# A change to a kernel

A Trainium2 kernel in Tile. Each change is traced through the code before it is run; then its result is given, and at the end why.

## The inputs

The reference program's inputs, by name, type and shape:

~~~text
L0_attn_x: float32 [8, 512, 256]
L0_attn_norm1_w: float32 [256]
L0_attn_norm2_w: float32 [256]
L0_attn_in_proj_w: float32 [1280, 256]
L0_attn_out_proj_w: float32 [256, 256]
L0_attn_fc_w: float32 [1024, 256]
L0_attn_proj_w: float32 [256, 1024]
L0_ffn_gate_w: float32 [8, 256]
L0_ffn_gate_b: float32 [8]
L0_ffn_w1: float32 [8, 256, 1024]
L0_ffn_b1: float32 [8, 1024]
L0_ffn_w3: float32 [8, 256, 1024]
L0_ffn_b3: float32 [8, 1024]
L0_ffn_w2: float32 [8, 512, 256]
L0_ffn_b2: float32 [8, 256]
L0_ffn_sw1: float32 [256, 1024]
L0_ffn_sb1: float32 [1024]
L0_ffn_sw3: float32 [256, 1024]
L0_ffn_sb3: float32 [1024]
L0_ffn_sw2: float32 [512, 256]
L0_ffn_sb2: float32 [256]
L1_attn_Wq: float32 [256, 1024]
L1_attn_Wk: float32 [256, 1024]
L1_attn_Wv: float32 [256, 512]
L1_attn_Wa: float32 [256, 8]
L1_attn_Wb: float32 [256, 8]
L1_attn_Wg: float32 [256, 512]
L1_attn_Wo: float32 [512, 256]
L1_attn_A_log: float32 [8]
L1_attn_dt_bias: float32 [8]
L1_attn_conv_q: float32 [1024, 4]
L1_attn_conv_k: float32 [1024, 4]
L1_attn_conv_v: float32 [512, 4]
L1_attn_o_norm_w: float32 [64]
L1_ffn_Wg: float32 [256, 1]
L1_ffn_Wq: float32 [256, 256]
L1_ffn_Wk: float32 [256, 256]
L1_ffn_Wv: float32 [256, 256]
L1_ffn_Wo: float32 [256, 256]
~~~

## The kernel

This version passes the check below. Parts that the changes do not touch are left out, as marked.

~~~python
import math
from contextlib import ExitStack
import numpy as np
import concourse.bacc as bacc
import concourse.bass as bass
import concourse.tile as tile
from concourse import mybir
from concourse.bass_utils import run_bass_kernel_spmd
from concourse._compat import with_exitstack
from concourse.masks import make_identity
F32 = mybir.dt.float32
R32 = mybir.dt.float32r
U32 = mybir.dt.uint32
# ... lines 14 to 17 left out
PSUM = bass.MemoryType.PSUM
DRAM = bass.MemoryType.DRAM
P = 128
B, T, D = 8, 512, 256
NT = T // P
DK = D // P
RES = 1.0 / math.sqrt(2.0)
E, I2 = 8, 1024
ALPHA, LIMIT = 1.702, 7.0
SLOTS = 256
# ... lines 28 to 31 left out
TILES = (2 * B * T - E) // SLOTS + E
# ... lines 33 to 38 left out
class Pair:
    def __init__(self, pool, shape, name, **kw):
        tag = kw.pop("tag", name)
        self.hi = pool.tile(shape, R32, name=f"{name}_hi", tag=f"{tag}_hi", **kw)
        self.lo = pool.tile(shape, R32, name=f"{name}_lo", tag=f"{tag}_lo", **kw)
    def __getitem__(self, key):
        p = object.__new__(Pair)
        p.hi, p.lo = self.hi[key], self.lo[key]
        return p
@with_exitstack
def block(ctx: ExitStack, tc: tile.TileContext, a: dict, out: bass.AP, parts="ABCD"):
    nc = tc.nc
    V, S, G, TE = nc.vector, nc.scalar, nc.gpsimd, nc.tensor
    const = ctx.enter_context(tc.tile_pool(name="const", bufs=1))
    def cst(shape, name):
        return const.tile(shape, F32, name=name, tag=name)
    ident = cst([P, P], "ident")
    make_identity(nc, ident)
    eps5 = cst([P, 1], "eps5")
    G.memset(eps5, 1e-5)
    eps6 = cst([P, 1], "eps6")
    G.memset(eps6, 1e-6)
    epsf = cst([P, 1], "epsf")
    G.memset(epsf, float(np.finfo(np.float32).eps))
    one = cst([P, 1], "one")
    G.memset(one, 1.0)
    def affine(ap, pattern, base, cm, op=ALU.is_ge, fill=0.0):
        G.affine_select(out=ap, in_=ap, pattern=pattern, compare_op=op, fill=fill, base=base, channel_multiplier=cm)
    def f32(ap):
        return ap.bitcast(F32)
    def products(ps, terms):
        n = 3 * len(terms)
        i = 0
        for l, r in terms:
            for x, y in ((l.hi, r.hi), (l.hi, r.lo), (l.lo, r.hi)):
                TE.matmul(ps, x, y, start=i == 0, stop=i == n - 1)
                i += 1
    def moments(pool, x, n):
        st = pool.tile([P, NT, 6], F32, name=f"st{n}", tag="st")
        mv = pool.tile([P, NT, 2], F32, name=f"mv{n}", tag="mv")
        for t in range(NT):
            V.bn_stats(st[:, t, :], x[:, t, :])
            V.bn_aggr(mv[:, t, :], st[:, t, :])
        return mv
    def seq(ap):
        return ap.rearrange("(t p) d -> p t d", p=P)
    def rows(ap):
        return ap.rearrange("(c p) f -> p c f", p=P)
    dram = ctx.enter_context(tc.tile_pool(name="dram", bufs=1, space=DRAM))
    x1 = [dram.tile([T, D], F32, name=f"x1_{b}") for b in range(B)]
    zs = [dram.tile([SLOTS, D], F32, name=f"zs{n}") for n in range(B * T // SLOTS)]
# ... lines 90 to 249 stand in the diff
    free = [cst([P, E], f"free{n}") for n in range(2)]
    first_slot = cst([P, E], "first_slot")
    G.iota(first_slot, [[CAP, E]], base=0, channel_multiplier=0, allow_small_or_imprecise_dtypes=True)
    V.tensor_copy(free[0], first_slot)
    back = cst([P, E], "back")
    G.iota(back, [[-1, E]], base=E, channel_multiplier=0, allow_small_or_imprecise_dtypes=True)
    gate_w = cst([P, DK, 32], "gate_w")
    nc.scalar.dma_start(gate_w, rows(a["gate_w"]))
    gate_b = cst([P, E], "gate_b")
# ... lines 259 to 261 left out
    affine(below, [[1, P]], -1, -1)
    ones = cst([P, P], "ones")
    G.memset(ones, 1.0)
    def scatter(index, src):
# ... lines 266 to 295 stand in the diff
            return sm.tile([P, n, E], F32, name=f"{tag}{b}", tag=tag)
        sc, bi, pick, s = s3("sc"), s3("bi"), s3("pick"), s3("s")
        top = sm.tile([P, NT], F32, name=f"top{b}", tag="top")
# ... lines 299 to 304 stand in the diff
        V.tensor_add(bi, sc, bc(gate_b, 1, NT))
        for n in range(2):
            o = hot[n][:, b]
            V.tensor_reduce(top, bi, AX.X, ALU.max)
            V.tensor_tensor(pick, bi, bc(top, 2, E), ALU.is_equal)
            V.tensor_mul(pick, pick, bc(back, 1, NT))
            V.tensor_reduce(top, pick, AX.X, ALU.max)
            V.tensor_tensor(o, bc(back, 1, NT), bc(top, 2, E), ALU.is_equal)
            if n == 0:
                V.scalar_tensor_tensor(bi, o, -3e38, bi, ALU.mult, ALU.add)
            V.tensor_mul(pick, o, sc)
            V.tensor_reduce(weight[n][:, b], pick, AX.X, ALU.add)
        own, past = s3("own", NT + 1), s3("past", NT + 1)
        V.memset(own[:, NT], 0.0)
        V.memset(past[:, 0], 0.0)
# ... lines 320 to 325 stand in the diff
        old, new = free[b % 2], free[(b + 1) % 2]
        V.tensor_add(s, ps[:, 0:NT], bc(old, 1, NT))
        V.tensor_add(new, ps[:, NT], old)
        for n in range(2):
            V.tensor_mul(pick, s, hot[n][:, b])
            V.tensor_reduce(slot[n][:, b], pick, AX.X, ALU.add)
            index = sm.tile([P, NT], U32, name=f"index{b}_{n}", tag=f"index{n}")
# ... lines 333 to 354 stand in the diff
        upto = sm.tile([P, E], F32, name="upto", tag="upto")
        V.tensor_tensor_scan(upto, count, count, 0.0, ALU.add, ALU.bypass)
# ... lines 357 to 363 stand in the diff
            h = hot[c].rearrange("p b t e -> p (b t) e")
            V.tensor_mul(pick, h, bc(shift, 1, B * NT))
            V.tensor_reduce(add, pick, AX.X, ALU.add)
            V.tensor_add(add, add, slot[c].rearrange("p b t -> p (b t)"))
# ... lines 368 to 376 stand in the diff
        V.tensor_scalar(which[:, 0], which[:, 0], E - 1.0, None, ALU.min)
        V.tensor_scalar(which[:, 2], done[:, :, E - 1], -1.0, 1.0, ALU.mult, ALU.add)
        V.tensor_mul(done, done, bc(count[0:1], 1, TILES))
        V.tensor_reduce(which[:, 1], done, AX.X, ALU.add)
        V.tensor_sub(which[:, 1], num[:, :, 0], which[:, 1])
        V.tensor_mul(which[:, 1], which[:, 1], which[:, 2])
        V.tensor_scalar(which[:, 2], which[:, 0], float(CAP), None, ALU.mult)
        V.scalar_tensor_tensor(which[:, 1], which[:, 1], float(SLOTS), which[:, 2], ALU.mult, ALU.add)
# ... lines 385 to 390 stand in the diff
            ring = cx.enter_context(tc.tile_pool(name="b_ring", bufs=2))
            tk = cx.enter_context(tc.tile_pool(name="b_tk", bufs=2))
            p1 = cx.enter_context(tc.tile_pool(name="b_p1", bufs=3, space=PSUM))
            po = cx.enter_context(tc.tile_pool(name="b_po", bufs=2, space=PSUM))
            M = SLOTS // P
            NF = I2 // 2 // P
            PIECE = WCOLS // 5
            ORDER = (2, 3, 0, 1, 4)
            class Weights:
                def __init__(self, pool, nm, src, b2, bufs=1):
# ... lines 401 to 405 left out
                    for n in ORDER:
                        self.raw[n] = ring.tile([P, PIECE], F32, name=f"raw{nm}_{n}", tag="raw", bufs=5)
                        nc.sync.dma_start(self.raw[n], src[:, n * PIECE : (n + 1) * PIECE])
                    self.parts = [Pair(pool, [P, PIECE], f"w{nm}_{n}", tag=f"w{n}") for n in range(5)]
                def split(self, n):
                    w = self.parts[n]
                    if n % 2:
                        S.copy(w.hi, self.raw[n])
                    else:
                        V.tensor_copy(w.hi, self.raw[n])
                    (V if n == 4 else G).tensor_sub(w.lo, self.raw[n], f32(w.hi))
                def inner(self, m, k, f):
                    return self.parts[2 * m + k][:, f * P : (f + 1) * P]
                def outer(self, f):
                    return self.parts[4][:, f * D : (f + 1) * D]
            class Unit:
# ... lines 422 to 425 left out
                def turn(self):
                    self.xT = xT = Pair(tk, [P, DK, SLOTS], f"xT{self.nm}", tag="xT")
                    pt = po.tile([P, DK, SLOTS], F32, name=f"pt{self.nm}", tag="po")
                    for c in range(DK):
                        for t in range(M):
                            TE.transpose(pt[:, c, t * P : (t + 1) * P], self.x[:, t, c * P : (c + 1) * P], ident)
                    S.copy(xT.hi, pt)
                    V.tensor_sub(xT.lo, pt, f32(xT.hi))
                def inner(self):
                    nm, w, xT = self.nm, self.w, self.xT
                    self.h = h = Pair(tk, [P, NF, SLOTS], f"h{nm}", tag="h")
                    for f in range(0, NF, 2):
# ... lines 438 to 457 left out
                        V.tensor_sub(h.lo[:, f : f + 2], g, f32(h.hi[:, f : f + 2]))
                        yield
                def outer(self):
                    nm, w, h = self.nm, self.w, self.h
                    y = tk.tile([P, M, D], F32, name=f"y{nm}", tag="y")
                    ps = po.tile([P, M, D], F32, name=f"py{nm}", tag="po")
                    for t in range(M):
                        products(ps[:, t], [(h[:, f, t * P : (t + 1) * P], w.outer(f)) for f in range(NF)])
                    V.scalar_tensor_tensor(y, ps, 1.0 / ALPHA, bc(w.b2, 1, M), ALU.mult, ALU.add)
                    nc.scalar.dma_start(seq(self.dst), y)
# ... lines 468 to 475 stand in the diff
                    u = Unit(nm, zs[n], ys[n])
                    u.w = shared
                    return u
                e = nc.sync.value_load(table[0:1, 0, n : n + 1], min_val=0, max_val=E - 1)
                at = nc.sync.value_load(table[0:1, 1, n : n + 1], min_val=0, max_val=E * CAP - SLOTS)
                u = Unit(nm, slots[bass.ds(at, SLOTS), :], ye[n * SLOTS : (n + 1) * SLOTS, :])
                u.w = Weights(ring, nm, a["expert"][bass.ds(e, 1)].rearrange("e p c -> p (e c)"), a["b2"][bass.ds(e, 1)].rearrange("e d -> (e d)").partition_broadcast(P), 4)
                return u
            AHEAD = 3
            U = {}
            def split(n, parts):
# ... lines 487 to 513 stand in the diff
        y = tk.tile([P, NT, D], F32, name=f"ysh{b}", tag="ysh")
        m = SLOTS // P
        for n in range(T // SLOTS):
            nc.sync.dma_start(y[:, n * m : (n + 1) * m, :], seq(ys[b * T // SLOTS + n]))
        G.tensor_add(x, x, y)
        for t in range(NT):
            for n in range(2):
                g = tk.tile([P, D], F32, name=f"got{b}_{t}_{n}", tag="got", bufs=8)
                i = b * NT + t
                G.indirect_dma_start(g, None, ye, bass.IndirectOffsetOnAxis(ap=row[n][:, i : i + 1], axis=0))
# ... lines 524 to 533 left out
    dec = cst([P, 3, B, NT, H1], "dec")
# ... lines 535 to 548 left out
    def decayed(b, t, what, ld, at, bufs, lds=2):
# ... lines 550 to 557 left out
    def load_keys(b, t, src, tag, ld, bufs=2, n=H1):
# ... lines 559 to 561 left out
    def gram_operands(b, t, ld, at, bufs, lds=2):
# ... lines 563 to 574 left out
    def substitute_(b, at, engine, tags=("A", "W")):
# ... lines 576 to 590 left out
    def projections(row):
        with ExitStack() as cx:
            wp = cx.enter_context(tc.tile_pool(name="c_w", bufs=1))
# ... lines 594 to 598 left out
            with tc.tile_pool(name="c_raw", bufs=2) as rp:
                for dst, n in ((wk, "gWk"), (wv, "gWv"), (wq, "gWq"), (wg, "gWg"), (wab, "gWab")):
                    for c in range(DK):
                        raw = rp.tile([P, dst.hi.shape[-1]], F32, name=f"raw{n}{c}", tag="raw")
# ... lines 603 to 615 left out
            pick = wp.tile([P, 4, 32], F32, name="pick")
# ... lines 617 to 619 left out
            sm = cx.enter_context(tc.tile_pool(name="c_sm", bufs=2))
            tk = cx.enter_context(tc.tile_pool(name="c_tk", bufs=2))
            ch = cx.enter_context(tc.tile_pool(name="c_ch", bufs=3))
# ... lines 623 to 651 left out
                ps = po.tile([P, 3, BG, NT, H1], F32, name=f"pdec{n}", tag="po")
# ... lines 653 to 656 left out
                pt = po.tile([P, P], F32, name=f"pal{n}", tag="po")
# ... lines 658 to 675 left out
                    return pm.tile(shape, F32, name=name, tag="pm")
# ... lines 677 to 690 left out
            def prepare(b):
                x = combine(b, row, tk)
                nc.sync.dma_start(seq(x2[b]), x)
                mv = moments(sm, x, f"c{b}")
                rs = sm.tile([P, NT], F32, name=f"crs{b}", tag="crs")
                S.activation(rs, mv[:, :, 1], AF.Sqrt, bias=eps5)
                V.reciprocal(rs, rs)
                z = tk.tile([P, NT, D], F32, name=f"cz{b}", tag="z")
                for t in range(NT):
                    V.tensor_scalar(z[:, t, :], x[:, t, :], mv[:, t, 0:1], rs[:, t : t + 1], ALU.subtract, ALU.mult)
                XT[b] = xT = Pair(tk, [P, DK, T], f"cxT{b}", tag="xT", bufs=3)
                for c in range(DK):
                    pt = pm.tile([P, T], F32, name=f"cpt{b}_{c}", tag="pm")
                    for t in range(NT):
                        TE.transpose(pt[:, t * P : (t + 1) * P], z[:, t, c * P : (c + 1) * P], ident)
                    S.copy(xT.hi[:, c], pt)
                    V.tensor_sub(xT.lo[:, c], pt, f32(xT.hi[:, c]))
            def project(b):
                xT = XT.pop(b)
                ps = po.tile([32, T], F32, name=f"pab{b}", tag="po")
# ... lines 711 to 714 left out
                    pab = po.tile([P, NT, 32], F32, name=f"pabt{b}", tag="po")
# ... lines 716 to 721 left out
                ss = pn.tile([P, T], F32, name=f"pss{b}", tag="pn")
# ... lines 723 to 727 left out
                    ps = pm.tile([P, T], F32, name=f"pc{b}_{at}_{n}", tag="pm")
# ... lines 729 to 754 left out
                    ps = pm.tile([P, H1, VD], F32, name=f"pg{b}_{t}", tag="pm")
# ... lines 756 to 775 left out
                    pt = pm.tile([P, NT, 4, 32], F32, name=f"psst{b}", tag="pm")
# ... lines 777 to 798 left out
        mv = sm.tile([P, 2], F32, name=f"smv{b}_{t}", tag="smv")
        V.bn_stats(st, x)
        V.bn_aggr(mv, st)
        rs = sm.tile([P, 1], F32, name=f"srs{b}_{t}", tag="srs")
# ... lines 803 to 807 left out
        V.scalar_tensor_tensor(tmp, z, 1.0, gate_row, ALU.mult, ALU.mult, accum_out=logit[:, b, t : t + 1])
# ... lines 809 to 817 left out
        ps = pp.tile([BG * NT, P], F32, name=f"pgates{n}", tag="pp")
# ... lines 819 to 827 left out
            lo = wp.tile([P, NT, H1, 64], F32, name="lo")
# ... lines 829 to 836 left out
                return pp.tile(shape, F32, name=name, tag="pp")
# ... lines 838 to 1011 left out
            def go(*gens):
                for g in gens:
                    next(g, None)
# ... lines 1015 to 1087 left out
    def chosen_attention(load_x):
        with ExitStack() as cx:
# ... lines 1090 to 1092 left out
            sm = cx.enter_context(tc.tile_pool(name="d_sm", bufs=3))
            tk = cx.enter_context(tc.tile_pool(name="d_tk", bufs=2))
            pp = cx.enter_context(tc.tile_pool(name="d_pp", bufs=2, space=PSUM))
            px = cx.enter_context(tc.tile_pool(name="d_px", bufs=4, space=PSUM))
            pv = cx.enter_context(tc.tile_pool(name="d_pv", bufs=2, space=PSUM))
# ... lines 1098 to 1119 left out
                row = tk.tile([P, T], F32, name=f"row{b}", tag="row", bufs=1)
# ... lines 1121 to 1139 left out
                place_ = sm.tile([P, NT], U32, name=f"place{b}", tag="place")
# ... lines 1141 to 1155 left out
                pt = pp.tile([P, DK, C1], F32, name=f"pcz{b}", tag="pp")
# ... lines 1157 to 1163 left out
                    ps = pp.tile([P, 2, C1], F32, name=f"pqk{b}_{n}", tag="pp")
# ... lines 1165 to 1174 left out
                ps = pp.tile([P, NS, D], F32, name=f"pv{b}", tag="pp")
# ... lines 1176 to 1193 left out
                    pt = pp.tile([H2, P], F32, name=f"pmx{b}_{s}", tag="pp")
# ... lines 1195 to 1202 left out
            def attend(b):
# ... lines 1204 to 1206 left out
                po = None
                for g in range(4):
                    if g % 2 == 0:
                        po = pv.tile([P, 2, C1], F32, name=f"po{b}_{g}", tag="pv")
# ... lines 1211 to 1236 left out
                    pt = pp.tile([P, H2, 32], F32, name=f"pto{b}_{s}", tag="pp")
# ... lines 1238 to 1242 left out
                pt = pp.tile([P, DK, C1], F32, name=f"pto{b}", tag="pp")
# ... lines 1244 to 1250 left out
                ps = pp.tile([P, NS, D], F32, name=f"pwo{b}", tag="pp")
# ... lines 1252 to 1280 left out
            for i, (f, start, steps) in enumerate(plan):
                for b in range(B):
                    for n in steps:
                        turns.setdefault(start + 8 * b + n, []).append((i, f, b))
            gens = {}
            for turn in sorted(turns):
                for _, f, b in sorted(turns[turn], key=lambda s: s[0]):
                    if (f, b) not in gens:
                        gens[f, b] = f(b)
                    next(gens[f, b])
                if turn == -21:
                    open_gates(1, sm, pp)
                    for dst, n in ((wq, "mWq"), (wk, "mWk"), (wv, "mWv"), (wo, "mWo")):
# ... lines 1294 to 1301 stand in the diff
            tk = cx.enter_context(tc.tile_pool(name="a_tk", bufs=2))
            pm = cx.enter_context(tc.tile_pool(name="a_pm", bufs=6, space=PSUM))
# ... lines 1304 to 1317 stand in the diff
                x = combine(b, row, tk)
                nc.sync.dma_start(seq(out[b]), x)
        return
    if "C" in parts:
        if "B" not in parts:
            def combine(b, row, tk):
                x = tk.tile([P, NT, D], F32, name=f"x{b}", tag="x")
# ... lines 1325 to 1331 stand in the diff
        if "C" not in parts:
            with ExitStack() as cx:
                sm = cx.enter_context(tc.tile_pool(name="t_sm", bufs=2))
                for b in range(B):
                    for t in range(NT):
                        x = sm.tile([P, D], F32, name=f"tx{b}{t}", tag="x")
                        nc.sync.dma_start(x, a["x"][b, t * P : (t + 1) * P, :])
                        for _ in score(b, t, x, sm, sm):
                            pass
                with tc.tile_pool(name="t_pp", bufs=2, space=PSUM) as pp:
                    open_gates(0, sm, pp)
        with tc.manual_schedule(engines={mybir.EngineType.PE, mybir.EngineType.DVE, mybir.EngineType.Activation, mybir.EngineType.SP}):
          chosen_attention(lambda b, x: nc.sync.dma_start(x, seq(x3[b] if "C" in parts else a["x"][b])))
    else:
        with tc.tile_pool(name="c_x", bufs=2) as tk:
# ... lines 1347 to 1350 left out
def layout(i):
# ... lines 1352 to 1354 left out
    def split(w):
        return np.concatenate([w[..., ::2], w[..., 1::2]], -1)
# ... lines 1357 to 1386 left out
~~~

## The check

Each version is built for the chip and then run in the instruction-level simulator with its race detector on. The run must end, and the outputs must be finite and agree with the reference within bounds. A version can fail by a data race, a semaphore race, a deadlock, NaN or inf, wrong values, a read of memory that it has not written, or a refusal by the build. The simulator fills memory that was never written with NaN and refuses most reads of bytes that still belong to an earlier tile. Tile gives a tile its slot at its first write; tiles of one tag take their slots in the order in which the code first writes them, while other ready work may be reordered; a deadlock over slots is found when the kernel is built. The race detector takes semaphore waits and drains, with what follows from them, as order. Queue order serves between TensorE's matmuls and transposes, except in the row-tile case below; on another engine it does not order a compute instruction's write after an earlier compute instruction's read, whatever the distance. It also counts as data races, when nothing orders them, two engines on one PSUM bank and 32-partition quadrant, reads included; two matmuls from different row tiles of one tiling mode into one bank and quadrant; and two Pool instructions in which different Q7 cores both read or both write the same 16 partitions, the cores being counted from each operand's start partition. A wait on an engine's compute instruction covers its earlier compute instructions. Most reads of SBUF or PSUM bytes last written under another tensor's name are refused, padding included.

## Change 1, to the kernel above

~~~diff
--- before.py
+++ after.py
@@ -90,160 +90,6 @@
     ys = [dram.tile([SLOTS, D], F32, name=f"ys{n}") for n in range(B * T // SLOTS)]
     slots = dram.tile([E * CAP, D], F32, name="slots")
     ye = dram.tile([TILES * SLOTS, D], F32, name="ye")
-    def first_block():
-        with ExitStack() as cx:
-            wp = cx.enter_context(tc.tile_pool(name="a_w", bufs=1))
-            win = Pair(wp, [P, 5, DK, D], "win")
-            wout = Pair(wp, [P, DK, D], "wout")
-            fc = Pair(wp, [P, 4, DK, D], "fc")
-            pj = Pair(wp, [P, 8, D], "pj")
-            nw = wp.tile([P, 2, DK], F32, name="nw")
-            nc.scalar.dma_start(nw, a["norm_w"])
-            with tc.tile_pool(name="a_raw", bufs=3) as rp:
-                def prepare(dst, src, norm):
-                    raw = rp.tile([P, DK, D], F32, name="raw", tag="raw")
-                    nc.sync.dma_start(raw, src)
-                    if norm is not None:
-                        for c in range(DK):
-                            S.activation(raw[:, c, :], raw[:, c, :], AF.Copy, scale=nw[:, norm, c : c + 1])
-                    V.tensor_copy(dst.hi, raw)
-                    G.tensor_sub(dst.lo, raw, f32(dst.hi))
-                for n in range(5):
-                    prepare(win[:, n], rows(a["in_proj"][:, n * D : (n + 1) * D]), 0)
-                prepare(wout, rows(a["out_proj"]), None)
-                for n in range(4):
-                    prepare(fc[:, n], rows(a["fc"][:, n * D : (n + 1) * D]), 1)
-                for n in range(4):
-                    prepare(pj[:, 2 * n : 2 * n + 2], rows(a["proj"][n * D : (n + 1) * D, :]), None)
-            heads = wp.tile([P, P], F32, name="heads")
-            G.memset(heads, 1.0 / 16)
-            hv = heads.rearrange("p (h c) -> p h c", c=16)
-            affine(hv, [[-16, 8], [0, 16]], 0, 1)
-            affine(hv, [[16, 8], [0, 16]], 15, -1)
-            first = [wp.tile([P, T], F32, name=f"first{n}") for n in range(2)]
-            for f in first:
-                G.memset(f, 0.0)
-            sm = cx.enter_context(tc.tile_pool(name="a_sm", bufs=3))
-            tk = cx.enter_context(tc.tile_pool(name="a_tk", bufs=2))
-            ch = cx.enter_context(tc.tile_pool(name="a_ch", bufs=2))
-            big = cx.enter_context(tc.tile_pool(name="a_big", bufs=1))
-            pm = cx.enter_context(tc.tile_pool(name="a_pm", bufs=6, space=PSUM))
-            po = cx.enter_context(tc.tile_pool(name="a_po", bufs=2, space=PSUM))
-            def turn(src, n):
-                dst = Pair(tk, [P, DK, T], f"hT{n}", tag="hT")
-                for c in range(DK):
-                    pt = pm.tile([P, T], F32, name=f"pt{n}_{c}", tag="pm")
-                    for t in range(NT):
-                        TE.transpose(pt[:, t * P : (t + 1) * P], src[:, t, c * P : (c + 1) * P], ident)
-                    S.copy(dst.hi[:, c], pt)
-                    V.tensor_sub(dst.lo[:, c], pt, f32(dst.hi[:, c]))
-                return dst
-            X, Z, H, Y = {}, {}, {}, {}
-            def start(b):
-                X[b] = x = tk.tile([P, NT, D], F32, name=f"x{b}", tag="x", bufs=3)
-                nc.sync.dma_start(x, seq(a["x"][b]))
-                mv = moments(sm, x, f"a{b}")
-                rs = sm.tile([P, 2, NT], F32, name=f"rs{b}", tag="rs")
-                V.tensor_scalar(rs[:, 0, :], mv[:, :, 1], 1e-5, None, ALU.add)
-                V.scalar_tensor_tensor(rs[:, 1, :], rs[:, 0, :], 1e-6, mv[:, :, 1], ALU.mult, ALU.add)
-                S.activation(rs, rs, AF.Sqrt)
-                V.reciprocal(rs, rs)
-                Z[b] = z = tk.tile([P, NT, D], F32, name=f"z{b}", tag="z")
-                h = tk.tile([P, NT, D], F32, name=f"h{b}", tag="h")
-                for t in range(NT):
-                    V.tensor_scalar(h[:, t, :], x[:, t, :], mv[:, t, 0:1], rs[:, 1, t : t + 1], ALU.subtract, ALU.mult)
-                    V.tensor_scalar(z[:, t, :], x[:, t, :], mv[:, t, 0:1], rs[:, 0, t : t + 1], ALU.subtract, ALU.mult)
-                H[b] = h
-            def mix(b):
-                hT = turn(H.pop(b), f"a{b}")
-                Y[b] = y = Pair(ch, [P, DK, T], f"y{b}", tag="y")
-                for c in range(DK):
-                    def project(which):
-                        ps = pm.tile([P, T], F32, name=f"pp{b}_{c}_{which}", tag="pm")
-                        products(ps, [(win[:, which, k, c * P : (c + 1) * P], hT[:, k]) for k in range(DK)])
-                        return ps
-                    def chan(tag):
-                        return ch.tile([P, T], F32, name=f"{tag}{b}_{c}", tag=tag)
-                    qp = project(0)
-                    q, r = chan("q"), chan("r")
-                    S.activation(r, qp, AF.Square)
-                    S.copy(q, qp)
-                    ap_ = project(3)
-                    dec = chan("a")
-                    S.activation(dec, ap_, AF.Tanh, scale=0.5, bias=one)
-                    V.tensor_scalar(dec, dec, 0.5, 0.5, ALU.mult, ALU.add)
-                    V.tensor_scalar(dec, dec, 0.6, 0.9995, ALU.max, ALU.min)
-                    kp = project(1)
-                    u = chan("k")
-                    S.activation(u, kp, AF.Tanh)
-                    vp = project(2)
-                    v = chan("v")
-                    S.copy(v, vp)
-                    G.tensor_mul(u, u, v)
-                    ms = pm.tile([P, T], F32, name=f"ms{b}_{c}", tag="pm")
-                    TE.matmul(ms, heads, r, start=True, stop=True)
-                    gp = project(4)
-                    g = chan("g")
-                    S.activation(g, gp, AF.Tanh, scale=0.5)
-                    S.activation(r, ms, AF.Sqrt, bias=epsf)
-                    f = first[c]
-                    V.tensor_copy(f[:, ::64], dec[:, ::64])
-                    pre = chan("pre")
-                    V.tensor_tensor_scan(pre, dec, f, 0.0, ALU.mult, ALU.max)
-                    V.scalar_tensor_tensor(u, pre, 1e-6, u, ALU.min, ALU.mult)
-                    V.tensor_tensor_scan(pre, dec, u, 0.0, ALU.mult, ALU.add)
-                    V.reciprocal(r, r)
-                    G.tensor_mul(q, q, r)
-                    V.scalar_tensor_tensor(q, q, 1e6, pre, ALU.mult, ALU.mult)
-                    G.tensor_sub(q, q, v)
-                    V.scalar_tensor_tensor(q, g, 1.0, q, ALU.add, ALU.mult)
-                    V.scalar_tensor_tensor(q, q, 0.5, v, ALU.mult, ALU.add)
-                    S.copy(y.hi[:, c], q)
-                    G.tensor_sub(y.lo[:, c], q, f32(y.hi[:, c]))
-            def join(b):
-                z, y = Z[b], Y.pop(b)
-                for t in range(NT):
-                    ps = po.tile([P, D], F32, name=f"po{b}_{t}", tag="po")
-                    products(ps, [(y[:, k, t * P : (t + 1) * P], wout[:, k]) for k in range(DK)])
-                    V.scalar_tensor_tensor(z[:, t, :], ps, RES, z[:, t, :], ALU.mult, ALU.add)
-                h = tk.tile([P, NT, D], F32, name=f"h2{b}", tag="h")
-                ss = sm.tile([P, NT], F32, name=f"ss{b}", tag="ss")
-                for t in range(NT):
-                    S.activation(h[:, t, :], z[:, t, :], AF.Square, accum_out=ss[:, t : t + 1])
-                S.activation(ss, ss, AF.Sqrt, bias=eps6, scale=1.0 / D)
-                V.reciprocal(ss, ss)
-                for t in range(NT):
-                    V.tensor_scalar(h[:, t, :], z[:, t, :], ss[:, t : t + 1], None, ALU.mult)
-                G.tensor_add(X[b], X[b], z)
-                H[b] = h
-            def feed(b):
-                x = X[b]
-                hT = turn(H.pop(b), f"m{b}")
-                sT = Pair(big, [P, 8, T], f"sT{b}", tag="sT")
-                for f in range(8):
-                    ps = pm.tile([P, T], F32, name=f"pf{b}_{f}", tag="pm")
-                    n, m = f // 2, f % 2 * P
-                    products(ps, [(fc[:, n, k, m : m + P], hT[:, k]) for k in range(DK)])
-                    s = ch.tile([P, T], F32, name=f"s{b}_{f}", tag="s")
-                    S.activation(s, ps, AF.Silu)
-                    S.copy(sT.hi[:, f], s)
-                    (V if f % 2 else G).tensor_sub(sT.lo[:, f], s, f32(sT.hi[:, f]))
-                for t in range(NT):
-                    ps = po.tile([P, D], F32, name=f"pq{b}_{t}", tag="po")
-                    products(ps, [(sT[:, f, t * P : (t + 1) * P], pj[:, f]) for f in range(8)])
-                    V.scalar_tensor_tensor(x[:, t, :], ps, RES, x[:, t, :], ALU.mult, ALU.add)
-            start(0)
-            for b in range(B + 2):
-                if b < B:
-                    mix(b)
-                if 0 < b <= B:
-                    feed(b - 1)
-                if b > 1:
-                    route(b - 2, X.pop(b - 2), sm, tk, pm)
-                if b < B - 1:
-                    start(b + 1)
-                if b < B:
-                    join(b)
     slot = [cst([P, B, NT], f"slot{n}") for n in range(2)]
     weight = [cst([P, B, NT], f"weight{n}") for n in range(2)]
     hot = [cst([P, B, NT, E], f"hot{n}") for n in range(2)]
@@ -266,30 +112,27 @@
         i = G.indirect_dma_start(slots, bass.IndirectOffsetOnAxis(ap=index, axis=0), src, None).ins
         tc.declare_no_dep(i, group="slots", reason="no slot is written twice")
         tc.add_to_no_dep_group("slots", i)
-    def route(b, x, sm, tk, pm):
-        nc.sync.dma_start(seq(x1[b]), x)
-        mv = moments(sm, x, f"b{b}")
-        rs = sm.tile([P, NT], F32, name=f"brs{b}", tag="brs")
-        S.activation(rs, mv[:, :, 1], AF.Sqrt, bias=eps5)
-        V.reciprocal(rs, rs)
-        z = tk.tile([P, NT, D], F32, name=f"bz{b}", tag="z")
+    def route(b, x, mv, rs, sm, tk, pm):
+        z = x
         for t in range(NT):
             V.tensor_scalar(z[:, t, :], x[:, t, :], mv[:, t, 0:1], rs[:, t : t + 1], ALU.subtract, ALU.mult)
         for n in range(T // SLOTS):
             m = SLOTS // P
             nc.sync.dma_start(seq(zs[b * T // SLOTS + n]), z[:, n * m : (n + 1) * m, :])
-        zT = tk.tile([P, DK, T], F32, name=f"bzT{b}", tag="zT", bufs=1)
+        zT = tk.tile([P, DK, T], F32, name=f"bzT{b}", tag="zT")
         for c in range(DK):
             pt = pm.tile([P, T], F32, name=f"pbz{b}_{c}", tag="pm")
             for t in range(NT):
                 TE.transpose(pt[:, t * P : (t + 1) * P], z[:, t, c * P : (c + 1) * P], ident)
             S.copy(zT[:, c, :], pt)
+        yield
         pl = pm.tile([P, P], F32, name=f"pl{b}", tag="pm")
         for t in range(NT):
             for k in range(DK):
                 TE.matmul(pl[32 * t : 32 * t + 32, :], gate_w[:, k, :], zT[:, k, t * P : (t + 1) * P], start=k == 0, stop=k == DK - 1, tile_position=(0, 32 * t))
         lg = sm.tile([P, P], F32, name=f"lg{b}", tag="lg")
         S.copy(lg, pl)
+        yield
         pl = pm.tile([P, NT, 32], F32, name=f"plt{b}", tag="pm")
         TE.transpose(pl, lg, ident)
         def s3(tag, n=NT):
@@ -299,6 +142,7 @@
         V.tensor_reduce(top, pl[:, :, 0:E], AX.X, ALU.max)
         V.tensor_sub(sc, pl[:, :, 0:E], bc(top, 2, E))
         S.activation(sc, sc, AF.Exp)
+        yield
         V.tensor_reduce(top, sc, AX.X, ALU.add)
         V.reciprocal(top, top)
         V.tensor_mul(sc, sc, bc(top, 2, E))
@@ -320,6 +164,7 @@
         V.tensor_add(own[:, 0:NT], hot[0][:, b], hot[1][:, b])
         for t in range(NT):
             V.tensor_add(past[:, t + 1], past[:, t], own[:, t])
+        yield
         ps = pm.tile([P, NT + 1, E], F32, name=f"psl{b}", tag="pm")
         TE.matmul(ps, below, own, start=True, stop=False)
         TE.matmul(ps, ones, past, start=False, stop=True)
@@ -333,22 +178,24 @@
             V.tensor_copy(index, slot[n][:, b])
             for t in range(NT):
                 scatter(index[:, t : t + 1], z[:, t, :])
-    def place(sm):
+        yield
+    padi = const.tile([P, 2, E], U32, name="padi")
+    def fill(pool):
+        zero = pool.tile([P, D], F32, name="zero", tag="y")
+        V.memset(zero, 0.0)
+        for n in range(2):
+            for e in range(E):
+                scatter(padi[:, n, e : e + 1], zero)
+    def place(sm, ch):
         last = free[B % 2]
-        zero = sm.tile([P, D], F32, name="zero", tag="zero")
-        V.memset(zero, 0.0)
         pad = sm.tile([P, 2, E], F32, name="pad", tag="pad")
         G.iota(pad, [[P, 2], [0, E]], base=0, channel_multiplier=1, allow_small_or_imprecise_dtypes=True)
         V.tensor_add(pad, pad, bc(last, 1, 2))
-        padi = sm.tile([P, 2, E], U32, name="padi", tag="padi")
         V.tensor_copy(padi, pad)
-        for n in range(2):
-            for e in range(E):
-                scatter(padi[:, n, e : e + 1], zero)
         n = B * T // SLOTS
         count = sm.tile([P, E], F32, name="count", tag="count")
         V.tensor_sub(count, last, first_slot)
-        step = sm.tile([P, E, n], F32, name="step", tag="step")
+        step = ch.tile([P, E, n], F32, name="step", tag="k")
         G.iota(step, [[0, E], [SLOTS, n]], base=0, channel_multiplier=0, allow_small_or_imprecise_dtypes=True)
         V.tensor_tensor(step, bc(count, 2, n), step, ALU.is_gt)
         V.tensor_reduce(count, step, AX.X, ALU.add)
@@ -357,7 +204,7 @@
         shift = sm.tile([P, E], F32, name="shift", tag="shift")
         V.tensor_sub(shift, upto, count)
         V.scalar_tensor_tensor(shift, shift, float(SLOTS), first_slot, ALU.mult, ALU.subtract)
-        pick = sm.tile([P, B * NT, E], F32, name="pick2", tag="pick2")
+        pick = ch.tile([P, B * NT, E], F32, name="pick2", tag="a")
         add = sm.tile([P, B * NT], F32, name="add", tag="add")
         row = []
         for c in range(2):
@@ -368,9 +215,9 @@
             r = const.tile([P, B * NT], U32, name=f"row{c}", tag=f"row{c}")
             V.tensor_copy(r, add)
             row.append(r)
-        num = sm.tile([1, TILES, E], F32, name="num", tag="num")
+        num = ch.tile([1, TILES, E], F32, name="num", tag="q")
         G.iota(num, [[1, TILES], [0, E]], base=0, channel_multiplier=0, allow_small_or_imprecise_dtypes=True)
-        done = sm.tile([1, TILES, E], F32, name="done", tag="done")
+        done = ch.tile([1, TILES, E], F32, name="done", tag="r")
         V.tensor_tensor(done, num, bc(upto[0:1], 1, TILES), ALU.is_ge)
         which = sm.tile([1, 3, TILES], F32, name="which", tag="which")
         V.tensor_reduce(which[:, 0], done, AX.X, ALU.add)
@@ -385,6 +232,239 @@
         table = const.tile([1, 2, TILES], I32, name="table")
         V.tensor_copy(table, which[:, 0:2])
         return row, table
+    def first_block():
+        with ExitStack() as cx:
+            wp = cx.enter_context(tc.tile_pool(name="a_w", bufs=1))
+            win = Pair(wp, [P, 5, DK, D], "win")
+            wout = Pair(wp, [P, DK, D], "wout")
+            fc = Pair(wp, [P, 4, DK, D], "fc")
+            pj = Pair(wp, [P, 8, D], "pj")
+            nw = wp.tile([P, 2, DK], F32, name="nw")
+            heads = wp.tile([P, P], F32, name="heads")
+            first = [wp.tile([P, T], F32, name=f"first{n}") for n in range(2)]
+            sm = cx.enter_context(tc.tile_pool(name="a_sm", bufs=3))
+            tk = cx.enter_context(tc.tile_pool(name="a_tk", bufs=1))
+            ch = cx.enter_context(tc.tile_pool(name="a_ch", bufs=2))
+            pm = cx.enter_context(tc.tile_pool(name="a_pm", bufs=4, space=PSUM))
+            pn = cx.enter_context(tc.tile_pool(name="a_pn", bufs=2, space=PSUM))
+            po = cx.enter_context(tc.tile_pool(name="a_po", bufs=2, space=PSUM))
+            def load(b):
+                X[b] = x = tk.tile([P, NT, D], F32, name=f"x{b}", tag="x", bufs=6)
+                nc.sync.dma_start(x, seq(a["x"][b]))
+            def prepare(dst, src, norm, n):
+                raw = ch.tile([P, DK, D], F32, name=f"raw{n}", tag=("q", "r", "a", "k")[n % 4])
+                nc.sync.dma_start(raw, src)
+                if norm is not None:
+                    for c in range(DK):
+                        S.activation(raw[:, c, :], raw[:, c, :], AF.Copy, scale=nw[:, norm, c : c + 1])
+                V.tensor_copy(dst.hi, raw)
+                (V if n % 2 else G).tensor_sub(dst.lo, raw, f32(dst.hi))
+            def turn(src, n):
+                dst = Pair(tk, [P, DK, T], f"hT{n}", tag="hT")
+                for c in range(DK):
+                    pt = pm.tile([P, T], F32, name=f"pt{n}_{c}", tag="pm")
+                    for t in range(NT):
+                        TE.transpose(pt[:, t * P : (t + 1) * P], src[:, t, c * P : (c + 1) * P], ident)
+                    S.copy(dst.hi[:, c], pt)
+                    V.tensor_sub(dst.lo[:, c], pt, f32(dst.hi[:, c]))
+                return dst
+            X, Z, H, Y, MV, RS, HT, CH, SS, ST, BRS = ({} for _ in range(11))
+            def stats(b):
+                MV[b] = mv = moments(sm, X[b], f"a{b}")
+                RS[b] = rs = sm.tile([P, 2, NT], F32, name=f"rs{b}", tag="rs")
+                V.tensor_scalar(rs[:, 0, :], mv[:, :, 1], 1e-5, None, ALU.add)
+                V.scalar_tensor_tensor(rs[:, 1, :], rs[:, 0, :], 1e-6, mv[:, :, 1], ALU.mult, ALU.add)
+            def start(b):
+                x, mv, rs = X[b], MV.pop(b), RS.pop(b)
+                Z[b] = z = tk.tile([P, NT, D], F32, name=f"z{b}", tag="z", bufs=3)
+                H[b] = h = tk.tile([P, NT, D], F32, name=f"h{b}", tag="h")
+                for t in range(NT):
+                    V.tensor_scalar(h[:, t, :], x[:, t, :], mv[:, t, 0:1], rs[:, 1, t : t + 1], ALU.subtract, ALU.mult)
+                for t in range(NT):
+                    V.tensor_scalar(z[:, t, :], x[:, t, :], mv[:, t, 0:1], rs[:, 0, t : t + 1], ALU.subtract, ALU.mult)
+            def mix(b):
+                hT = HT.pop(b)
+                for c in range(DK):
+                    def project(which):
+                        ps = pm.tile([P, T], F32, name=f"pp{b}_{c}_{which}", tag="pm")
+                        products(ps, [(win[:, which, k, c * P : (c + 1) * P], hT[:, k]) for k in range(DK)])
+                        return ps
+                    def chan(tag):
+                        return ch.tile([P, T], F32, name=f"{tag}{b}_{c}", tag=tag)
+                    qp = project(0)
+                    q, r = chan("q"), chan("r")
+                    S.activation(r, qp, AF.Square)
+                    S.copy(q, qp)
+                    ap_ = project(3)
+                    dec = chan("a")
+                    S.activation(dec, ap_, AF.Tanh, scale=0.5, bias=one)
+                    V.tensor_scalar(dec, dec, 0.5, 0.5, ALU.mult, ALU.add)
+                    V.tensor_scalar(dec, dec, 0.6, 0.9995, ALU.max, ALU.min)
+                    f = first[c]
+                    V.tensor_copy(f[:, ::64], dec[:, ::64])
+                    yield
+                    kp = project(1)
+                    u = chan("k")
+                    S.activation(u, kp, AF.Tanh)
+                    vp = project(2)
+                    v = chan("v")
+                    S.copy(v, vp)
+                    G.tensor_mul(u, u, v)
+                    pre = chan("pre")
+                    V.tensor_tensor_scan(pre, dec, f, 0.0, ALU.mult, ALU.max)
+                    yield
+                    ms = pn.tile([P, T], F32, name=f"ms{b}_{c}", tag="pn")
+                    TE.matmul(ms, heads, r, start=True, stop=True)
+                    gp = project(4)
+                    g = chan("g")
+                    S.activation(g, gp, AF.Tanh, scale=0.5)
+                    V.scalar_tensor_tensor(u, pre, 1e-6, u, ALU.min, ALU.mult)
+                    V.tensor_tensor_scan(pre, dec, u, 0.0, ALU.mult, ALU.add)
+                    CH[b, c] = q, r, ms, v, g, pre
+                    yield
+            def roots(b):
+                due = []
+                for c in range(DK):
+                    if (b, c) in CH:
+                        q, r, ms, v, g, pre = CH[b, c]
+                        S.activation(r, ms, AF.Sqrt, bias=epsf)
+                if b - 1 in SS:
+                    ss = SS[b - 1]
+                    S.activation(ss, ss, AF.Sqrt, bias=eps6, scale=1.0 / D)
+                    due.append(ss)
+                if b + 1 in RS:
+                    rs = RS[b + 1]
+                    S.activation(rs, rs, AF.Sqrt)
+                    due.append(rs)
+                if b - 3 in MV:
+                    BRS[b - 3] = rs = sm.tile([P, NT], F32, name=f"brs{b - 3}", tag="brs")
+                    S.activation(rs, MV[b - 3][:, :, 1], AF.Sqrt, bias=eps5)
+                    due.append(rs)
+                for r in due:
+                    V.reciprocal(r, r)
+            def after(b):
+                Y[b] = y = Pair(tk, [P, DK, T], f"y{b}", tag="y")
+                parts_ = [CH.pop((b, c)) for c in range(DK)]
+                for q, r, ms, v, g, pre in parts_:
+                    V.reciprocal(r, r)
+                    G.tensor_mul(q, q, r)
+                    yield
+                for q, r, ms, v, g, pre in parts_:
+                    V.scalar_tensor_tensor(q, q, 1e6, pre, ALU.mult, ALU.mult)
+                    G.tensor_sub(q, q, v)
+                    yield
+                for c, (q, r, ms, v, g, pre) in enumerate(parts_):
+                    V.scalar_tensor_tensor(q, g, 1.0, q, ALU.add, ALU.mult)
+                    V.scalar_tensor_tensor(q, q, 0.5, v, ALU.mult, ALU.add)
+                    S.copy(y.hi[:, c], q)
+                    G.tensor_sub(y.lo[:, c], q, f32(y.hi[:, c]))
+                    yield
+            def join(b):
+                z, y = Z[b], Y.pop(b)
+                SS[b] = ss = sm.tile([P, NT], F32, name=f"ss{b}", tag="ss")
+                junk = ch.tile([P, D], F32, name=f"junk{b}", tag="s")
+                for n in range(0, NT, 2):
+                    ps = po.tile([P, 2, D], F32, name=f"po{b}_{n}", tag="po")
+                    for j in range(2):
+                        products(ps[:, j], [(y[:, k, (n + j) * P : (n + j + 1) * P], wout[:, k]) for k in range(DK)])
+                    V.scalar_tensor_tensor(z[:, n : n + 2, :], ps, RES, z[:, n : n + 2, :], ALU.mult, ALU.add)
+                    for t in range(n, n + 2):
+                        S.activation(junk, z[:, t, :], AF.Square, accum_out=ss[:, t : t + 1])
+                G.tensor_add(X[b], X[b], z)
+            def rescale(b):
+                z, ss = Z[b], SS.pop(b)
+                for t in range(NT):
+                    V.tensor_scalar(z[:, t, :], z[:, t, :], ss[:, t : t + 1], None, ALU.mult)
+            def inner(b):
+                hT = HT.pop(("m", b))
+                ST[b] = sT = Pair(tk, [P, 8, T], f"sT{b}", tag="sT")
+                for f in range(8):
+                    ps = pm.tile([P, T], F32, name=f"pf{b}_{f}", tag="pm")
+                    n, m = f // 2, f % 2 * P
+                    products(ps, [(fc[:, n, k, m : m + P], hT[:, k]) for k in range(DK)])
+                    s = ch.tile([P, T], F32, name=f"s{b}_{f}", tag="s")
+                    S.activation(s, ps, AF.Silu)
+                    S.copy(sT.hi[:, f], s)
+                    (V if f % 2 else G).tensor_sub(sT.lo[:, f], s, f32(sT.hi[:, f]))
+                    yield
+            def outer(b):
+                x, sT = X[b], ST.pop(b)
+                for n in range(0, NT, 2):
+                    ps = po.tile([P, 2, D], F32, name=f"pq{b}_{n}", tag="po")
+                    for j in range(2):
+                        t = n + j
+                        products(ps[:, j], [(sT[:, f, t * P : (t + 1) * P], pj[:, f]) for f in range(8)])
+                    V.scalar_tensor_tensor(x[:, n : n + 2, :], ps, RES, x[:, n : n + 2, :], ALU.mult, ALU.add)
+                    yield
+                nc.sync.dma_start(seq(x1[b]), x)
+                MV[b] = moments(sm, x, f"b{b}")
+                yield
+            def go(*gens):
+                for g in gens:
+                    next(g, None)
+            none = iter(())
+            load(0)
+            nc.scalar.dma_start(nw, a["norm_w"])
+            stats(0)
+            load(1)
+            for n in (0, 3, 1, 2, 4):
+                prepare(win[:, n], rows(a["in_proj"][:, n * D : (n + 1) * D]), 0, n)
+            roots(-1)
+            start(0)
+            HT[0] = turn(H.pop(0), "a0")
+            G.memset(heads, 1.0 / 16)
+            hv = heads.rearrange("p (h c) -> p h c", c=16)
+            affine(hv, [[-16, 8], [0, 16]], 0, 1)
+            affine(hv, [[16, 8], [0, 16]], 15, -1)
+            for f in first:
+                G.memset(f, 0.0)
+            for i in range(B + 4):
+                steps = mix(i) if i < B else none
+                if i + 2 < B:
+                    load(i + 2)
+                go(steps)
+                if i == 0:
+                    prepare(wout, rows(a["out_proj"]), None, 0)
+                if i + 1 < B:
+                    stats(i + 1)
+                go(steps)
+                go(steps)
+                if i == 0:
+                    for n in range(4):
+                        prepare(fc[:, n], rows(a["fc"][:, n * D : (n + 1) * D]), 1, n)
+                for _ in steps:
+                    pass
+                roots(i)
+                if i == 0:
+                    for n in range(4):
+                        prepare(pj[:, 2 * n : 2 * n + 2], rows(a["proj"][n * D : (n + 1) * D, :]), None, n)
+                tail = after(i) if i < B else none
+                out_ = outer(i - 2) if i - 2 in ST else none
+                way = route(i - 3, X.pop(i - 3), MV.pop(i - 3), BRS.pop(i - 3), sm, tk, pm) if i - 3 in BRS else none
+                if i - 1 in SS:
+                    rescale(i - 1)
+                go(tail)
+                go(out_)
+                go(way)
+                go(tail)
+                go(out_)
+                if i - 1 in Z:
+                    HT["m", i - 1] = turn(Z.pop(i - 1), f"m{i - 1}")
+                go(tail)
+                go(out_)
+                in_ = inner(i - 1) if ("m", i - 1) in HT else none
+                go(in_, way, in_, tail)
+                if i + 1 < B:
+                    start(i + 1)
+                go(in_, way, in_, tail, in_, way, in_, tail, in_)
+                if i + 1 < B:
+                    HT[i + 1] = turn(H.pop(i + 1), f"a{i + 1}")
+                go(in_)
+                for _ in way:
+                    pass
+                if i < B:
+                    join(i)
+            return place(sm, ch)
     def experts(row, table):
         with ExitStack() as cx:
             wp = cx.enter_context(tc.tile_pool(name="b_w", bufs=1))
@@ -468,8 +548,6 @@
             before = 8
             order = [("s", n) for n in range(before)] + [("e", n) for n in range(TILES)] + [("s", n) for n in range(before, B * T // SLOTS)]
             shared = Weights(wp, "s", a["expert"][E], a["b2"][E].partition_broadcast(P))
-            for n in ORDER:
-                shared.split(n)
             def unit(kind, n):
                 nm = f"{kind}{n}"
                 if kind == "s":
@@ -487,27 +565,36 @@
                 if n in U and U[n].w is not shared:
                     for p in parts:
                         U[n].w.split(p)
-            for i in range(AHEAD):
-                U[i] = unit(*order[i])
-            U[0].turn()
-            for i in range(len(order)):
-                if i + AHEAD < len(order):
-                    U[i + AHEAD] = unit(*order[i + AHEAD])
-                for s, _ in enumerate(U[i].inner()):
-                    if s == 0:
-                        split(i + 1, (1,))
-                    elif s == 1:
-                        if i + 1 in U:
-                            U[i + 1].turn()
-                    elif s == 3:
-                        if i:
-                            U.pop(i - 1).outer()
-                        split(i + 1, (4,))
-                    elif s == 4:
-                        split(i + 2, (2, 3))
-                    elif s == 5:
-                        split(i + 2, (0,))
-            U.pop(len(order) - 1).outer()
+            def work(span):
+                for i in span:
+                    if i + AHEAD < len(order):
+                        U[i + AHEAD] = unit(*order[i + AHEAD])
+                    for s, _ in enumerate(U[i].inner()):
+                        if s == 0:
+                            split(i + 1, (1,))
+                        elif s == 1:
+                            if i + 1 in U:
+                                U[i + 1].turn()
+                        elif s == 3:
+                            if i:
+                                U.pop(i - 1).outer()
+                            split(i + 1, (4,))
+                        elif s == 4:
+                            split(i + 2, (2, 3))
+                        elif s == 5:
+                            split(i + 2, (0,))
+            most = {ET.SP, ET.PE, ET.Activation, ET.DVE}
+            with tc.manual_schedule(engines=most):
+                for i in range(AHEAD):
+                    U[i] = unit(*order[i])
+                for n in ORDER:
+                    shared.split(n)
+                U[0].turn()
+                fill(tk)
+                work(range(before - 2))
+            with tc.manual_schedule(engines=most | {ET.Pool}):
+                work(range(before - 2, len(order)))
+                U.pop(len(order) - 1).outer()
     def combine(b, row, tk):
         x = tk.tile([P, NT, D], F32, name=f"x{b}", tag="x")
         nc.sync.dma_start(x, seq(x1[b]))
@@ -1294,8 +1381,11 @@
                         weights(dst, n)
                     for n in range(RING):
                         clear(n)
+    ET = mybir.EngineType
+    row = None
     if "A" in parts:
-        first_block()
+        with tc.manual_schedule(engines={ET.SP, ET.PE, ET.Activation, ET.DVE}):
+            row, table = first_block()
     elif "B" in parts:
         with ExitStack() as cx:
             sm = cx.enter_context(tc.tile_pool(name="a_sm", bufs=3))
@@ -1304,14 +1394,16 @@
             for b in range(B):
                 x = tk.tile([P, NT, D], F32, name=f"x{b}", tag="x", bufs=3)
                 nc.sync.dma_start(x, seq(a["x"][b]))
-                route(b, x, sm, tk, pm)
-    row = None
+                nc.sync.dma_start(seq(x1[b]), x)
+                mv = moments(sm, x, f"b{b}")
+                rs = sm.tile([P, NT], F32, name=f"brs{b}", tag="brs")
+                S.activation(rs, mv[:, :, 1], AF.Sqrt, bias=eps5)
+                V.reciprocal(rs, rs)
+                for _ in route(b, x, mv, rs, sm, tk, pm):
+                    pass
+            row, table = place(sm, sm)
     if "B" in parts:
-        with tc.tile_pool(name="a_place", bufs=1) as sm:
-            row, table = place(sm)
-        ET = mybir.EngineType
-        with tc.manual_schedule(engines={ET.SP, ET.PE, ET.Activation, ET.DVE, ET.Pool}):
-            experts(row, table)
+        experts(row, table)
     if parts[-1] == "A" or parts[-1] == "B":
         with tc.tile_pool(name="c_x", bufs=2) as tk:
             for b in range(B):
@@ -1325,7 +1417,6 @@
                 nc.sync.dma_start(x, seq(a["x"][b]))
                 return x
         projections(row)
-        ET = mybir.EngineType
         with tc.manual_schedule(engines={ET.PE, ET.DVE, ET.Activation, ET.Pool, ET.SP}):
             recurrence()
     if "D" in parts:
~~~

### Trace

1. Hunks in order.
   - Old `first_block` is removed.
   - `route` takes `mv, rs`, normalises `x` in place (`z = x`) and becomes a generator with five yields.
   - `fill(pool)` is split out of `place`. `padi` moves to `const`, and `zero` takes tag "y".
   - `place` takes `ch` and puts step, pick2, num and done on tags "k", "a", "q", "r".
   - New `first_block`: `tk` bufs=1, `ch` bufs=2; PSUM pm 4, pn 2, po 2. Weight staging `raw` is on `ch` tags q/r/a/k. The loop is pipelined over `range(B + 4)`.
   - `experts`: `shared.split` moves, `fill(tk)` is added, and there are two `manual_schedule` regions.
   - Bottom: `first_block` runs under `manual_schedule(engines={ET.SP, ET.PE, ET.Activation, ET.DVE})`; the B-only path is rewritten.

2. `route`. z aliases x, so is x1 stored before x is overwritten? `outer` issues `nc.sync.dma_start(seq(x1[b]), x)` and `moments` on x one iteration earlier. The in-place `V.tensor_scalar(z[:, t, :], x[:, t, :], ...)` is on the same tile, so Tile sees the write after read. The scatter reads normalised z, as before. Closed.

3. `fill`. Who writes `padi` before its read? `place` does `V.tensor_copy(padi, pad)`, and `place` returns before `experts` is called. `zero` is [P, D] on tag "y" of `tk` (bufs=2) and is written by `V.memset` in full. The first expert unit is order index 8, created at i=5 (i + AHEAD), after `fill` in the code. Its read of `slots` therefore follows the scatters. Closed.

4. Dictionary keys. MV is shared by "a" and "b" statistics.
   - Prologue: `stats(0)` sets MV[0] and RS[0]; `roots(-1)` finds only RS[0]; `start(0)` pops both.
   - i=0: `stats(1)` and `roots(0)`; MV holds only 1, and -3 is absent.
   - i=2: `outer(0)` sets MV[0].
   - i=3: `roots(3)` finds 0 and makes BRS[0]; `route(0)` pops both.
   - i=10: `route(7)`. i=11 has no work.
   Keys i+1 and i-3 never meet. Closed.

5. x slots, bufs=6. `load(i + 2)` takes the slot of x_{i-4}. Its last use is `route(i-4)` in iteration i-1, and `for _ in way: pass` finishes that before iteration i. Closed. z with bufs=3: z_{i+1} takes the slot of z_{i-2}, which was turned in iteration i-1. Closed.

6. hT, bufs=1. `inner` yields eight times. `go(in_, way, in_, tail)` gives two and the next `go` five, so f=0..6 are done when `HT[i + 1] = turn(...)` is reached; f=7 follows in `go(in_)`. Does the new hT wait on a later reader?
   - `S.copy(dst.hi[:, c], pt)` must wait until the f=7 matmuls have read the old hT.
   - PE itself is not behind that copy: it issues the transposes into two tiles (pt c0, c1) and then f=7.
   - The pm order is pf5, pf6, pt0, pt1, pf7. With four slots pf7 takes the slot of pf5, whose Silu is earlier on Activation.
   PE proceeds and releases hT, and the copy follows. Closed.

7. y, sT, pn and PSUM. y is read by `join(i)` and rewritten by `after(i + 1)`. sT_{i-2} is read by the first two `go(out_)`, before `in_` is made. `ms` has two slots for c=0 and c=1, read in `roots`. PSUM totals 4 + 2 + 2 = 8 banks, which is what the Trainium skill's PSUM page gives per partition. Closed.

8. Staging on `ch`, prologue. `prepare` order 0, 3, 1, 2, 4 gives tags q, k, r, a, q. These have two slots each and no other holder. Closed.

9. Staging at i=0.
   - After the first `go(steps)`, q_0_0 and r_0_0 each hold one slot. The wout raw takes the other q slot and is released by its copy and subtract. Nothing later is needed for that.
   - After the third `go(steps)`, c=0 is complete. fc raws take the free slots of q, r, a, k, and the c=1 tiles follow once these are released. Closed.

10. Staging of pj. `for _ in steps: pass` runs c=1, so q_0_1 and r_0_1 are now written. `CH[b, c] = q, r, ms, v, g, pre` keeps both q tiles for later code. Tag "q" in `ch` has two slots, held by q_0_0 and q_0_1. Then `roots(0)` is followed, with i == 0, by `prepare(pj[:, 2 * n : 2 * n + 2], ..., None, n)`. For n=0 the tag is "q", with no `bufs` override. When is a q slot released?
    - The later uses of q_0_0 are all in `after(0)`: `G.tensor_mul(q, q, r)`, `V.scalar_tensor_tensor(q, q, 1e6, pre, ...)`, and so on to `S.copy(y.hi[:, c], q)` and `G.tensor_sub(y.lo[:, c], ...)`.
    - `tail = after(i)` is created after the pj block, and its first `go(tail)` comes later still.

11. The cycle for that tile.
    - SP: `nc.sync.dma_start(raw, src)` is raw's first write and waits for a q slot.
    - DVE: `V.tensor_copy(dst.hi, raw)` waits for that DMA.
    - DVE, later in the code: `V.reciprocal(r, r)` and `V.scalar_tensor_tensor(q, ...)` in `after(0)`, which must run before any q slot is released.
    Could DVE run `after(0)` first? The call is under `manual_schedule` with `ET.DVE` and `ET.SP` in its set. If that keeps these engines in code order, the copy stays ahead of the reciprocal. The Trainium skill does not define `manual_schedule`; the naming of engines and the hand interleaving through `go` both fit code order. The last two q steps are on Activation and Pool, but both need the DVE result, so leaving Pool out of the set does not break the cycle.

12. Is there another free slot? n=1 on tag "r" has the same shape: r_0_0 and r_0_1 are read by `V.reciprocal` and `G.tensor_mul` in `after(0)`. Tags "a" and "k" are free, since dec and u end inside `mix`. Only q and r block, and q blocks first.

13. Remaining places. `place` reuses k, a, q, r after the loop, when all have been released; the largest tile there is 39 * 8 * 4 = 1248 bytes against 2048. In `experts`, units 0 to 2 are shared and create no new raws before `shared.split`, so the five raw slots are released in time. SBUF in `first_block` is about 61952 for weights, 94208 for `tk` and 32768 for `ch`, or 188928 bytes per partition plus small tiles and constants. That is below the roughly 208 KiB usable; the full total cannot be formed from the printed lines.

14. Weighing. One fault is found: the pj staging at i=0 asks for a "q" slot while both are held until DVE work placed behind its own consumer. With code order on DVE it is certain, and it is met while the build schedules. The forecast is a deadlock over slots, found by the build. The one reservation is the undefined ordering of `manual_schedule`.

Verdict before the run: it deadlocks (chance of passing: 8 in 100).

### Result

The version deadlocked.

~~~text
DeadlockException: Deadlock detected!
Tile raw0_493 (needed by I-494, InstDMACopy from kernel.py::256) is waiting for a slot of tag 'q' of pool 'a_ch' (bufs=2); all of that tag's slots are held by q0_0_341, q0_1_439.
If the tiles on a line above must be live at the same time, raise bufs= for their tag or give some of them another tag.
  line 1474, in kernel: with tile.TileContext(nc) as tc:
~~~

## Trying a fix

Steps 10 to 12 found this fault. The message's `raw0_493`, written first by DMA I-494, is the pj staging tile with n=0; `q0_0_341` and `q0_1_439` hold both `a_ch` slots of "q". Tag "r" would block next, so the staging needs "a" and "k", which step 12 finds free.

~~~diff
--- before.py
+++ after.py
@@ -438,5 +438,5 @@
                 if i == 0:
                     for n in range(4):
-                        prepare(pj[:, 2 * n : 2 * n + 2], rows(a["proj"][n * D : (n + 1) * D, :]), None, n)
+                        prepare(pj[:, 2 * n : 2 * n + 2], rows(a["proj"][n * D : (n + 1) * D, :]), None, 2 + n % 2)
                 tail = after(i) if i < B else none
                 out_ = outer(i - 2) if i - 2 in ST else none
~~~

The four pj tiles alternate between "a" and "k". The last uses of `dec` and `u` are scans in `mix`, ahead of the pj copies on DVE, so no slot waits on `after(0)`. Each raw is freed by its own copy and subtract, and parity still picks the same subtract engine. No space is added. The risk left is a later fault that the build had not reached, such as one in the expert regions; passing is more likely than not. Chance of passing: 77 in 100.

The patched version passed the check.

The run confirms that staging the pj pieces on "a" and "k" removes the deadlock, and that no later fault in the check lay behind it; the patched version was not run on a chip. The patch cures the fault for the check. It gives up spreading those pieces over four tags, so the next `dec` and `u` tiles follow them in their slots. The text before the run says that the staging needs "a" and "k"; that is too strong, since tag "s" of `ch` has tiles of the same size and no holder before the pj block at i=0.

## Why change 1 failed

A tile that needs a slot when all of its tag's slots are held waits until an earlier tile of its tag is released, and that release must not depend on the new tile. Here it does, because it stands behind the new tile's own reader on an engine kept in code order. The message gives the wait for a slot; code order under `manual_schedule` is inferred. Before the change the staging had its own pool `a_raw`, closed before any `mix`, so it shared no slots with the loop.

On a chip. The build stops while the instructions are being ordered, so no program exists and nothing reaches a chip.

The trace in hindsight. Step 10 decided it and step 11 closed the cycle. Several tiles are called raw0, but the number of the second holder is below that of the waiting tile, so it is the pj one and not the win, wout or fc one, which steps 8 and 9 had cleared. Step 11 rested on a guess, that `manual_schedule` keeps the listed engines in code order; the result agrees with it. Step 12's block on tag "r" was never reached, since "q" stops first; its finding that "a" and "k" are free is borne out by the patched version. The doubt in step 13 about the space of `first_block` is settled by that version too, which keeps the pools and tile sizes.

To carry over. When staging buffers are moved onto a tag that a pipelined loop also uses, count at each new request the tiles of that tag still held for later code, and check whether the release that it waits for depends on the new tile, be it through data or by standing, on an engine kept in code order, behind an instruction that waits for that tile.
